# A change to a kernel

A Trainium2 kernel in Tile for eight cores. Each change is traced through the code before it is run; then its result is given, and at the end why.

## The inputs

From the reference program:

~~~python
kernel_name = 'mk_hybrid_d1_jaxref_r8_787530'
~~~

The reference program's inputs, by name, type and shape, before any split over the cores:

~~~text
L0_attn_a_x: bfloat16 [8, 256, 128]
L0_attn_a_w_qkv: bfloat16 [3072, 128]
L0_attn_a_w_out: bfloat16 [128, 1024]
L0_attn_a_rel_bias: bfloat16 [255, 16]
L0_attn_b_w_kv_down: bfloat16 [128, 128]
L0_attn_b_w_kv_up: bfloat16 [128, 2048]
L0_attn_b_w_q: bfloat16 [128, 1024]
L0_attn_b_w_out: bfloat16 [1024, 128]
L0_ffn_Wr: bfloat16 [128, 8]
L0_ffn_br: bfloat16 [8]
L0_ffn_ln_g: bfloat16 [128]
L0_ffn_ln_b: bfloat16 [128]
L0_ffn_W1: bfloat16 [8, 128, 512]
L0_ffn_b1: bfloat16 [8, 512]
L0_ffn_W2: bfloat16 [8, 512, 128]
L0_ffn_b2: bfloat16 [8, 128]
~~~

## The kernel

This version passes the check below.

~~~python
import concourse.bass as bass
from concourse import mybir
from concourse.masks import make_identity
F32 = mybir.dt.float32
BF16 = mybir.dt.bfloat16
U32 = mybir.dt.uint32
ALU = mybir.AluOpType
AF = mybir.ActivationFunctionType
AX = mybir.AxisListType
EPS = 1e-5
SUM_LO, SUM_HI = 1e-20, 1e25
def input_shard_spec():
    return {"L0_attn_a_x": (("core_a", "core_b", "hbm"), None, None)}
def kernel(tc, ins, outs):
    nc = tc.nc
    out = outs[0]
    with tc.sbuf_pool(name="const", bufs=1) as cp, tc.sbuf_pool(name="work", bufs=2) as wp, tc.psum_pool(
        name="big", bufs=4
    ) as pb, tc.psum_pool(name="small", bufs=2) as ps, tc.tile_pool(name="dram", bufs=1, space=bass.MemoryType.DRAM) as dp:
        nc.scalar.preload_act_table_set("natural_log_exp_and_others")
        warm = cp.tile([128, 512], BF16, name="warm")
        nc.vector.memset(warm[:], 0.0)
        xb = cp.tile([128, 2, 128], BF16, name="xb")
        nc.sync.dma_start(out=xb[:], in_=ins["L0_attn_a_x"][0].rearrange("(t p) c -> p t c", p=128))
        hk = cp.tile([128, 256, 16], BF16, name="hk")
        rb = ins["L0_attn_a_rel_bias"][:, :]
        pad = dp.tile([383, 16], BF16, name="pad")
        nc.scalar.dma_start(out=pad[0:255, :], in_=rb)
        nc.scalar.dma_start(out=pad[255:383, :], in_=rb[254:255, :].to_broadcast([128, 16]))
        pa = pad[:, :]
        wqkv = cp.tile([128, 3, 8, 128], BF16, name="wqkv")
        wsrc = ins["L0_attn_a_w_qkv"][:, :].rearrange("(d s hh h) c -> hh d s h c", s=3, hh=2, h=8)
        for hh in range(2):
            nc.sync.dma_start(out=wqkv[hh * 64 : hh * 64 + 64, 0:2], in_=wsrc[hh][:, 0:2])
        hsrc = bass.AP(pa.tensor, pa.offset + 128 * 16, [[16, 128], [1, 128 * 16]])
        nc.sync.dma_start(out=hk[:, 128:256].rearrange("p m h -> p (m h)"), in_=hsrc)
        for hh in range(2):
            nc.sync.dma_start(out=wqkv[hh * 64 : hh * 64 + 64, 2:3], in_=wsrc[hh][:, 2:3])
        w1 = cp.tile([128, 8, 512], BF16, name="w1")
        nc.sync.dma_start(out=w1[:], in_=ins["L0_ffn_W1"][:, :, :].rearrange("e d f -> d e f"))
        hsrc = bass.AP(pa.tensor, pa.offset, [[16, 128], [1, 128 * 16]])
        nc.sync.dma_start(out=hk[:, 0:128].rearrange("p m h -> p (m h)"), in_=hsrc)
        ident = cp.tile([128, 128], BF16, name="ident")
        make_identity(nc, ident[:])
        va = cp.tile([128, 2, 16, 65], BF16, name="va")
        nc.gpsimd.memset(va[:, :, :, 64:65], 1.0)
        b1 = cp.tile([128, 512], BF16, name="b1")
        nc.gpsimd.memset(b1[:], 0.0)
        b1l = cp.tile([128, 512], BF16, name="b1l")
        nc.gpsimd.memset(b1l[:], 0.0)
        b2 = cp.tile([128, 128], BF16, name="b2")
        nc.gpsimd.memset(b2[:], 0.0)
        bsel = cp.tile([128, 255], BF16, name="bsel")
        nc.gpsimd.memset(bsel[:], 0.0)
        iota = cp.tile([128, 8], F32, name="iota")
        nc.gpsimd.iota(iota[:], pattern=[[1, 8]], base=0, channel_multiplier=0, allow_small_or_imprecise_dtypes=True)
        ohp = [cp.tile([128, 128], BF16, name=f"ohp{t}") for t in range(2)]
        for t in range(2):
            nc.gpsimd.memset(ohp[t][:], 0.0)
        cmask = cp.tile([128, 128], BF16, name="cmask")
        nc.gpsimd.memset(cmask[:], 0.0)
        nc.gpsimd.affine_select(
            out=cmask[:], in_=cmask[:], pattern=[[1, 128]], compare_op=ALU.is_ge, fill=-1e30, base=0, channel_multiplier=-1
        )
        vb = cp.tile([128, 2, 16, 65], BF16, name="vb")
        nc.gpsimd.memset(vb[:, :, :, 64:65], 1.0)
        flip8 = cp.tile([128, 128], BF16, name="flip8")
        nc.gpsimd.memset(flip8[:], 0.0)
        nc.gpsimd.affine_select(
            out=flip8[:], in_=flip8[:], pattern=[[1, 128]], compare_op=ALU.not_equal, fill=8.0, base=-127, channel_multiplier=1
        )
        ones = cp.tile([128, 128], BF16, name="ones")
        nc.gpsimd.memset(ones[:], 1.0)
        ident8 = cp.tile([128, 128], BF16, name="ident8")
        nc.sync.dma_start(out=bsel[:, 127:128], in_=ins["L0_ffn_ln_b"][:].unsqueeze(1))
        nc.sync.dma_start(out=b1l[0:8, :], in_=ins["L0_ffn_b1"][:, :])
        woa = cp.tile([128, 1024], BF16, name="woa")
        nc.sync.dma_start(out=woa[:], in_=ins["L0_attn_a_w_out"][:, :])
        wr = cp.tile([128, 8], BF16, name="wr")
        nc.sync.dma_start(out=wr[:], in_=ins["L0_ffn_Wr"][:, :])
        br = cp.tile([128, 8], BF16, name="br")
        brs = ins["L0_ffn_br"][:]
        nc.sync.dma_start(out=br[:], in_=bass.AP(brs.tensor, brs.offset, [[0, 128], [1, 8]]))
        gb = cp.tile([128, 1], BF16, name="gb")
        nc.sync.dma_start(out=gb[:], in_=ins["L0_ffn_ln_g"][:].unsqueeze(1))
        nc.sync.dma_start(out=b2[0:8, :], in_=ins["L0_ffn_b2"][:, :])
        w2 = cp.tile([128, 8, 4, 128], BF16, name="w2")
        nc.sync.dma_start(out=w2[:], in_=ins["L0_ffn_W2"][:, :, :].rearrange("e (p k) d -> p e k d", k=4))
        wkd = cp.tile([128, 128], BF16, name="wkd")
        nc.sync.dma_start(out=wkd[:], in_=ins["L0_attn_b_w_kv_down"][:, :])
        wku = cp.tile([128, 2048], BF16, name="wku")
        nc.sync.dma_start(out=wku[:], in_=ins["L0_attn_b_w_kv_up"][:, :])
        wqb = cp.tile([128, 1024], BF16, name="wqb")
        nc.sync.dma_start(out=wqb[:], in_=ins["L0_attn_b_w_q"][:, :])
        wob = cp.tile([128, 8, 128], BF16, name="wob")
        nc.sync.dma_start(out=wob[:], in_=ins["L0_attn_b_w_out"][:, :].rearrange("(k p) c -> p k c", k=8))
        wps = ps.tile([128, 512], F32, tag="s0", name="wps")
        for _ in range(9):
            nc.tensor.matmul(wps[:], warm[:, 0:128], warm[:], start=True, stop=True)
        gbf = cp.tile([128, 1], F32, name="gbf")
        nc.gpsimd.tensor_copy(gbf[:], gb[:])
        brf = cp.tile([128, 8], F32, name="brf")
        nc.gpsimd.tensor_copy(brf[:], br[:])
        def stats(x, t, n):
            st = wp.tile([128, 6], F32, tag=f"st{t}", name="st")
            nc.vector.bn_stats(st[:], x[:, t, :])
            mv = wp.tile([128, 2], F32, tag=f"mv{t}", name="mv")
            nc.vector.bn_aggr(mv[:], st[:])
            v = wp.tile([128, 2], F32, tag=f"v{t}", name="v")
            nc.vector.tensor_scalar(v[:, 0:1], mv[:, 1:2], EPS, None, ALU.add)
            if n > 1:
                nc.vector.tensor_scalar(v[:, 1:2], mv[:, 1:2], 1.0 + EPS, EPS * EPS, ALU.mult, ALU.add)
            ln = wp.tile([128, 2], F32, tag=f"ln{t}", name="ln")
            nc.scalar.activation(ln[:, 0:n], v[:, 0:n], AF.Ln)
            r = wp.tile([128, 2], F32, tag=f"r{t}", name="r")
            nc.scalar.activation(r[:, 0:n], ln[:, 0:n], AF.Exp, scale=-0.5)
            return mv, r
        def ln_T(x, t, dst):
            mv, r = stats(x, t, 1)
            z = wp.tile([128, 128], BF16, tag=f"z{t}", name="z")
            nc.vector.tensor_scalar(z[:], x[:, t, :], mv[:, 0:1], r[:, 0:1], ALU.subtract, ALU.mult)
            p = ps.tile([128, 128], BF16, tag=f"s{t}", name="zp")
            nc.tensor.transpose(p[:], z[:], ident[:])
            nc.vector.tensor_copy(dst, p[:])
        xanT = cp.tile([128, 256], BF16, name="xanT")
        for t in range(2):
            ln_T(xb, t, xanT[:, t * 128 : t * 128 + 128])
        nc.vector.tensor_scalar(ident8[:], ident[:], 8.0, None, ALU.mult)
        wT = cp.tile([128, 3, 8, 128], BF16, name="wT")
        def weights_T(s):
            for g in range(2):
                p = pb.tile([128, 4, 128], BF16, tag="b", name="wtp")
                for h in range(4):
                    nc.tensor.transpose(p[:, h, :], wqkv[:, s, g * 4 + h, :], ident[:])
                (nc.scalar.copy if g else nc.vector.tensor_copy)(wT[:, s, g * 4 : g * 4 + 4], p[:])
        weights_T(0)
        weights_T(1)
        woT = cp.tile([128, 8, 128], BF16, name="woT")
        def prep_wo():
            p = ps.tile([128, 8, 128], BF16, tag="s1", name="wop")
            wov = woa[:].rearrange("o (hh h d) -> o hh h d", hh=2, h=8)
            for h in range(8):
                for hh in range(2):
                    nc.tensor.transpose(p[hh * 64 : hh * 64 + 64, h, :], wov[:, hh, h, :], ident[:])
            nc.vector.tensor_copy(woT[:], p[:])
        def out_T(On, OT, g, t):
            p = ps.tile([128, 4, 128], BF16, tag=f"s{t}", name="otp")
            for k in range(4):
                a = (g * 4 + k) * 2
                nc.tensor.transpose(p[:, k, :], On[:, a : a + 2, :].rearrange("p a b -> p (a b)"), ident[:])
            nc.vector.tensor_copy(OT[:, g * 4 : g * 4 + 4], p[:])
        def attn_out(OT, woX, xin, xout, t):
            y = ps.tile([128, 128], F32, tag=f"s{t}", name="yp")
            for k in range(8):
                nc.tensor.matmul(y[:], OT[:, k, :], woX[:, k, :], start=(k == 0), stop=(k == 7))
            nc.vector.tensor_tensor(xout[:, t, :], y[:], xin[:, t, :], ALU.add)
        def norm_group(op, On, s0, n, inv):
            nc.vector.reciprocal(inv[:, s0 : s0 + n], op[:, 0:n, 64])
            nc.vector.tensor_tensor(
                On[:, s0 : s0 + n, :],
                op[:, 0:n, 0:64],
                inv[:, s0 : s0 + n].unsqueeze(2).to_broadcast([128, n, 64]),
                ALU.mult,
            )
        def safe_rows(sp, n, w):
            mx = wp.tile([128, n], F32, tag="smx", name="smx")
            nm = wp.tile([128, n], F32, tag="snm", name="snm")
            pr = wp.tile([128, n, 256], BF16, tag="spr", name="spr")
            for k in range(n):
                nc.vector.tensor_reduce(mx[:, k : k + 1], sp[k][:, 0:w], AX.X, ALU.max)
            nc.vector.tensor_scalar(nm[:], mx[:], -0.125, None, ALU.mult)
            for k in range(n):
                nc.scalar.activation(pr[:, k, 0:w], sp[k][:, 0:w], AF.Exp, bias=nm[:, k : k + 1], scale=0.125)
            tp = ps.tile([128, n, 2, 128], BF16, tag="s0", name="stp")
            for k in range(n):
                for jb in range(w // 128):
                    nc.tensor.transpose(tp[:, k, jb, :], pr[:, k, jb * 128 : jb * 128 + 128], ident[:])
            pt = wp.tile([128, n, 2, 128], BF16, tag="spt", name="spt")
            nc.vector.tensor_copy(pt[:, :, 0 : w // 128], tp[:, :, 0 : w // 128])
            return pt
        hb = hk[:]
        def bias_a(sp, hh, h0, t):
            for a in range(2):
                base = hb.offset + hh * 8 + h0 + a
                if t:
                    bias = bass.AP(hb.tensor, base + 127 * 16, [hb.ap[0], [128 * 16, 2], [-16, 128]])
                    nc.tensor.matmul(sp[:, a], ident8[:], bias, start=False, stop=(a == 1))
                else:
                    bias = bass.AP(hb.tensor, base + 255 * 16, [hb.ap[0], [-16, 128]])
                    nc.tensor.matmul(sp[:, a, 0], ident8[:], bias, start=False, stop=False)
                    bias = bass.AP(hb.tensor, base + 255 * 16, [hb.ap[0], [0, 128]])
                    nc.tensor.matmul(sp[:, a, 1], ident8[:], bias, start=False, stop=(a == 1))
        def rows_bias_a(sp, hh, h, t):
            if t:
                nc.tensor.matmul(sp[:, 0:256], flip8[:], hk[:, :, hh * 8 + h], start=True, stop=False)
            else:
                nc.tensor.matmul(sp[:, 0:128], flip8[:], hk[:, 128:256, hh * 8 + h], start=True, stop=False)
                bias = bass.AP(hb.tensor, hb.offset + hh * 8 + h + 255 * 16, [hb.ap[0], [0, 128]])
                nc.tensor.matmul(sp[:, 128:256], flip8[:], bias, start=False, stop=False)
        def mask_b(sp, hh, h0, t):
            w = sp.shape[1]
            nc.tensor.matmul(
                sp[:, :, t, :], ident[:], cmask[:].unsqueeze(1).to_broadcast([128, w, 128]), start=False, stop=True
            )
        def rows_mask_b(sp, hh, h, t):
            nc.tensor.matmul(sp[:, t * 128 : t * 128 + 128], cmask[:], ident[:], start=True, stop=False)
        def attend(q, k, v, nb, add, rows_add, t, inv, safe=False):
            OT = wp.tile([128, 8, 128], BF16, tag=f"OT{t}", name="OT")
            On = wp.tile([128, 16, 64], BF16, tag=f"On{t}", name="On")
            for h in range(8) if safe else ():
                sp = [pb.tile([128, 256], F32, tag="b", name="ssp") for _ in range(2)]
                for hh in range(2):
                    r = slice(hh * 64, hh * 64 + 64)
                    rows_add(sp[hh], hh, h, t)
                    for jb in range(nb):
                        blk = sp[hh][:, jb * 128 : jb * 128 + 128]
                        nc.tensor.matmul(blk, q(t)[r, h, :], k(jb)[r, h, :], start=False, stop=(jb == nb - 1))
                pt = safe_rows(sp, 2, nb * 128)
                op = ps.tile([128, 2, 65], F32, tag="s1", name="sop")
                for hh in range(2):
                    for jb in range(nb):
                        nc.tensor.matmul(
                            op[:, hh, :], pt[:, hh, jb], v[:, jb, h * 2 + hh, :], start=(jb == 0), stop=(jb == nb - 1)
                        )
                norm_group(op, On, h * 2, 2, inv)
                if h % 4 == 3:
                    out_T(On, OT, h // 4, t)
            w = 4 // nb
            for g in () if safe else range(8 // w):
                sp = [pb.tile([128, w, nb, 128], F32, tag="b", name="sp") for _ in range(2)]
                for a in range(w):
                    for jb in range(nb):
                        for hh in range(2):
                            r = slice(hh * 64, hh * 64 + 64)
                            nc.tensor.matmul(
                                sp[hh][:, a, jb, :],
                                k(jb)[r, g * w + a, :],
                                q(t)[r, g * w + a, :],
                                start=(a == 0 and jb == 0),
                                stop=False,
                            )
                pt = wp.tile([128, 2, w, nb, 128], BF16, tag=f"PT{t}", name="PT")
                for hh in range(2):
                    add(sp[hh], hh, g * w, t)
                    nc.scalar.activation(pt[:, hh], sp[hh][:], AF.Exp, scale=0.125)
                for a0 in range(0, w, 2):
                    op = ps.tile([128, 2, 2, 65], F32, tag=f"s{t}", name="op")
                    for a in range(2):
                        for hh in range(2):
                            for jb in range(nb):
                                nc.tensor.matmul(
                                    op[:, a, hh, :],
                                    pt[:, hh, a0 + a, jb, :],
                                    v[:, jb, (g * w + a0 + a) * 2 + hh, :],
                                    start=(jb == 0),
                                    stop=(jb == nb - 1),
                                )
                    norm_group(op[:].rearrange("p a h c -> p (a h) c"), On, (g * w + a0) * 2, 4, inv)
                if (g * w + w) % 4 == 0:
                    out_T(On, OT, (g * w + w) // 4 - 1, t)
            return OT
        aqT = cp.tile([128, 8, 256], BF16, name="aqT")
        akT = cp.tile([128, 8, 256], BF16, name="akT")
        inv = cp.tile([128, 2, 2, 16], F32, name="inv")
        def attn_a_proj(xnT):
            for hp in range(4):
                for s, dst in ((0, aqT), (1, akT)):
                    p = pb.tile([128, 2, 256], F32, tag="b", name="qkp")
                    for j in range(2):
                        nc.tensor.matmul(p[:, j, :], wT[:, s, hp * 2 + j, :], xnT[:], start=True, stop=True)
                    (nc.vector.tensor_copy if s else nc.scalar.copy)(dst[:, hp * 2 : hp * 2 + 2, :], p[:])
            weights_T(2)
            for g in range(2):
                for t in range(2):
                    p = ps.tile([128, 8, 64], F32, tag=f"s{t}", name="vp")
                    nc.tensor.matmul(
                        p[:].rearrange("p a b -> p (a b)"),
                        xnT[:, t * 128 : t * 128 + 128],
                        wT[:, 2, g * 4 : g * 4 + 4, :].rearrange("p a b -> p (a b)"),
                        start=True,
                        stop=True,
                    )
                    (nc.scalar.copy if t else nc.vector.tensor_copy)(va[:, t, g * 8 : g * 8 + 8, 0:64], p[:])
        def attn_a(xin, xout, t, safe=False, prep=None):
            OT = attend(
                lambda t: aqT[:, :, t * 128 : t * 128 + 128],
                lambda t: akT[:, :, t * 128 : t * 128 + 128],
                va, 2, bias_a, rows_bias_a, t, inv[:, 0, t], safe,
            )
            if prep:
                prep()
            attn_out(OT, woT, xin, xout, t)
        bqT = [cp.tile([128, 8, 128], BF16, name=f"bqT{t}") for t in range(2)]
        bkT = [cp.tile([128, 8, 128], BF16, name=f"bkT{t}") for t in range(2)]
        def attn_b_proj(xin, t):
            xnT = wp.tile([128, 128], BF16, tag=f"bxnT{t}", name="xnT")
            ln_T(xin, t, xnT[:])
            p = ps.tile([128, 128], F32, tag=f"s{t}", name="lp")
            nc.tensor.matmul(p[:], wkd[:], xnT[:], start=True, stop=True)
            latT = wp.tile([128, 128], BF16, tag=f"latT{t}", name="latT")
            nc.vector.tensor_copy(latT[:], p[:])
            for dst, w, src, eng in ((bqT, wqb, xnT, nc.scalar.copy), (bkT, wku, latT, nc.vector.tensor_copy)):
                for g in range(2):
                    p = ps.tile([128, 4, 128], F32, tag=f"s{t}", name="qkp")
                    for j in range(4):
                        k = g * 4 + j
                        nc.tensor.matmul(p[:, j, :], w[:, k * 128 : k * 128 + 128], src[:], start=True, stop=True)
                    eng(dst[t][:, g * 4 : g * 4 + 4, :], p[:])
            for g in range(2):
                p = ps.tile([128, 8, 64], F32, tag=f"s{t}", name="vp")
                nc.tensor.matmul(
                    p[:].rearrange("p a b -> p (a b)"),
                    latT[:],
                    wku[:, 1024 + g * 512 : 1024 + g * 512 + 512],
                    start=True,
                    stop=True,
                )
                (nc.scalar.copy if g else nc.vector.tensor_copy)(vb[:, t, g * 8 : g * 8 + 8, 0:64], p[:])
        def attn_b(xin, xout, t, safe=False):
            OT = attend(lambda t: bqT[t], lambda t: bkT[t], vb, t + 1, mask_b, rows_mask_b, t, inv[:, 1, t], safe)
            attn_out(OT, wob, xin, xout, t)
        def ffn_route(xin, t):
            mv, r = stats(xin, t, 2)
            z = wp.tile([128, 128], BF16, tag=f"z{t}", name="z")
            nc.vector.tensor_scalar(z[:], xin[:, t, :], mv[:, 0:1], None, ALU.subtract)
            p = ps.tile([128, 128], BF16, tag=f"s{t}", name="zp")
            nc.tensor.transpose(p[:], z[:], ident[:])
            zT = wp.tile([128, 128], BF16, tag=f"zT{t}", name="zT")
            nc.vector.tensor_copy(zT[:], p[:])
            lp = ps.tile([128, 8], F32, tag=f"s{t}", name="lgp")
            nc.tensor.matmul(lp[:], zT[:], wr[:], start=True, stop=True)
            lg = wp.tile([128, 8], F32, tag=f"lg{t}", name="lg")
            nc.vector.scalar_tensor_tensor(lg[:], lp[:], r[:, 0:1], brf[:], ALU.mult, ALU.add)
            mx = wp.tile([128, 8], F32, tag=f"mx{t}", name="mx")
            nc.vector.max(mx[:], lg[:])
            ix = wp.tile([128, 8], U32, tag=f"ix{t}", name="ix")
            nc.vector.max_index(ix[:], mx[:], lg[:])
            ohr = wp.tile([128, 8], BF16, tag=f"ohr{t}", name="ohr")
            nc.vector.scalar_tensor_tensor(
                ohr[:], iota[:], ix[:, 0:1], r[:, 1:2].to_broadcast([128, 8]), ALU.is_equal, ALU.mult
            )
            xnT = wp.tile([128, 128], BF16, tag=f"fxnT{t}", name="fxnT")
            nc.scalar.activation(xnT[:], zT[:], AF.Copy, scale=gbf[:, 0:1])
            xm = wp.tile([128, 8, 128], BF16, tag=f"xm{t}", name="xm")
            for g in range(2):
                mp = ps.tile([128, 4, 128], BF16, tag=f"s{t}", name="mp")
                for e in range(4):
                    nc.tensor.transpose(mp[:, e, :], ohr[:, g * 4 + e : g * 4 + e + 1].to_broadcast([128, 128]), ident[:])
                nc.vector.tensor_tensor(
                    xm[:, g * 4 : g * 4 + 4, :], mp[:], xnT[:].unsqueeze(1).to_broadcast([128, 4, 128]), ALU.mult
                )
            oh = ohp[t]
            nc.vector.tensor_scalar(oh[:, 0:8], iota[:], ix[:, 0:1], None, ALU.is_equal)
            p = ps.tile([128, 128], BF16, tag=f"s{t}", name="ohp")
            nc.tensor.transpose(p[:], oh[:], ident[:])
            ohT = wp.tile([128, 128], BF16, tag=f"ohT{t}", name="ohT")
            nc.vector.tensor_copy(ohT[:], p[:])
            ld = wp.tile([128, 8], F32, tag=f"ld{t}", name="ld")
            nc.vector.tensor_scalar(ld[:], lg[:], mx[:, 0:1], None, ALU.subtract)
            le = wp.tile([128, 8], F32, tag=f"le{t}", name="le")
            gs = wp.tile([128, 1], F32, tag=f"gs{t}", name="gs")
            nc.scalar.activation(le[:], ld[:], AF.Exp, accum_out=gs[:])
            gate = wp.tile([128, 1], F32, tag=f"gate{t}", name="gate")
            nc.vector.reciprocal(gate[:], gs[:])
            return xm, ohT, oh, gate
        def ffn_mlp(xin, xout, t, routed):
            xm, ohT, oh, gate = routed
            hT = wp.tile([128, 4, 128], BF16, tag=f"hT{t}", name="hT")
            for k0 in (0, 2):
                hp = ps.tile([128, 2, 128], F32, tag=f"s{t}", name="hp")
                for e0 in (0, 4):
                    for k in range(2):
                        for e in range(e0, e0 + 4):
                            nc.tensor.matmul(
                                hp[:, k, :],
                                w1[:, e, :].rearrange("d (p k) -> d p k", k=4)[:, :, k0 + k],
                                xm[:, e, :],
                                start=(e == 0 and k == 0),
                                stop=False,
                            )
                for k in range(2):
                    nc.tensor.matmul(
                        hp[:, k, :],
                        b1[:].rearrange("e (p k) -> e p k", k=4)[:, :, k0 + k],
                        ohT[:],
                        start=False,
                        stop=(k == 1),
                    )
                nc.scalar.activation(hT[:, k0 : k0 + 2], hp[:], AF.Relu)
            zm = wp.tile([128, 8, 128], BF16, tag=f"zm{t}", name="zm")
            for g in range(2):
                zp = pb.tile([128, 4, 128], F32, tag="b", name="z2p")
                for k in range(4):
                    nc.tensor.matmul(zp[:], hT[:, k, :], w2[:, g * 4 : g * 4 + 4, k, :], start=(k == 0), stop=(k == 3))
                nc.vector.tensor_tensor(
                    zm[:, g * 4 : g * 4 + 4, :],
                    zp[:],
                    oh[:, g * 4 : g * 4 + 4].unsqueeze(2).to_broadcast([128, 4, 128]),
                    ALU.mult,
                )
            yp = ps.tile([128, 128], F32, tag=f"s{t}", name="yp")
            nc.tensor.matmul(yp[:], ohT[:], b2[:], start=True, stop=False)
            for e in range(8):
                nc.tensor.matmul(yp[:], ident[:], zm[:, e, :], start=False, stop=(e == 7))
            nc.vector.scalar_tensor_tensor(xout[:, t, :], yp[:], gate[:, 0:1], xin[:, t, :], ALU.mult, ALU.add)
        x1 = cp.tile([128, 2, 128], F32, name="x1")
        x2 = cp.tile([128, 2, 128], F32, name="x2")
        x3 = cp.tile([128, 2, 128], F32, name="x3")
        mine = cp.tile([128, 2, 128], BF16, name="mine")
        every = cp.tile([128, 8, 2, 128], BF16, name="every")
        def count_bad():
            cl = wp.tile([128, 64], F32, tag="cl", name="cl")
            rows = inv[:].rearrange("p k t h -> p (k t h)")
            nc.vector.tensor_scalar(cl[:], rows, 1.0 / SUM_HI, 1.0 / SUM_LO, ALU.max, ALU.min)
            bad = wp.tile([128, 64], BF16, tag="bad", name="bad")
            nc.vector.tensor_tensor(bad[:], cl[:], rows, ALU.not_equal)
            bc = ps.tile([128, 64], F32, tag="s1", name="bc")
            nc.tensor.matmul(bc[:], ones[:], bad[:], start=True, stop=True)
            nbad = cp.tile([128, 1], F32, name="nbad")
            nc.vector.tensor_reduce(nbad[:], bc[:], AX.X, ALU.add)
            flag = cp.tile([128, 1], mybir.dt.int32, name="flag")
            nc.vector.tensor_copy(flag[:], nbad[:])
            return flag
        def b1_shift():
            bp = pb.tile([128, 512], F32, tag="b", name="bp")
            nc.tensor.matmul(bp[:], ident[:], b1l[:], start=True, stop=False)
            for e in range(8):
                nc.tensor.matmul(bp[:], bsel[:, 127 - e : 255 - e], w1[:, e, :], start=False, stop=(e == 7))
            nc.scalar.copy(b1[0:8, :], bp[0:8, :])
        attn_a_proj(xanT)
        attn_a(xb, x1, 0, prep=prep_wo)
        r0 = ffn_route(x1, 0)
        attn_a(xb, x1, 1, prep=b1_shift)
        r1 = ffn_route(x1, 1)
        ffn_mlp(x1, x2, 0, r0)
        attn_b_proj(x2, 0)
        ffn_mlp(x1, x2, 1, r1)
        attn_b(x2, x3, 0)
        attn_b_proj(x2, 1)
        r0 = ffn_route(x3, 0)
        attn_b(x2, x3, 1)
        r1 = ffn_route(x3, 1)
        ffn_mlp(x3, mine, 0, r0)
        flag = count_bad()
        ffn_mlp(x3, mine, 1, r1)
        redo = nc.values_load(flag[0:1, 0:1], min_val=0, max_val=128 * 64)
        with tc.If(redo > 0, preferred_fallthrough_block=False):
            for t in range(2):
                attn_a(xb, x1, t, safe=True)
            for t in range(2):
                ffn_mlp(x1, x2, t, ffn_route(x1, t))
            for t in range(2):
                attn_b_proj(x2, t)
            for t in range(2):
                attn_b(x2, x3, t, safe=True)
            for t in range(2):
                ffn_mlp(x3, mine, t, ffn_route(x3, t))
        with tc.collective(replica_groups=[list(range(8))], shared_outs=[every[:]], sems=1) as cc:
            (recv,) = cc.sems
            cc.remote_dma_broadcast_einops(every[:], mine[:], remote_sem=recv, repeat="R p t c -> S p R t c")
            cc.wait_inc(recv, 16, acquire=[every[:]])
        for g, eng in ((0, nc.sync), (1, nc.scalar)):
            eng.dma_start(
                out=out[g * 4 : g * 4 + 4].rearrange("r (t p) c -> p (r t) c", p=128),
                in_=every[:, g * 4 : g * 4 + 4].rearrange("p r t c -> p (r t) c"),
            )
~~~

## The check

Each version is built for the chip and then run in the instruction-level simulator with its race detector on. The run must end, and the outputs must be finite and agree with the reference within bounds. A version can fail by a data race, a semaphore race, a deadlock, NaN or inf, wrong values, a read of memory that it has not written, or a refusal by the build. The simulator fills memory that was never written with NaN and refuses most reads of bytes that still belong to an earlier tile. Tile gives a tile its slot at its first write; tiles of one tag take their slots in the order in which the code first writes them, while other ready work may be reordered; a deadlock over slots is found when the kernel is built. The race detector takes semaphore waits and drains, with what follows from them, as order. Queue order serves between TensorE's matmuls and transposes, except in the row-tile case below; on another engine it does not order a compute instruction's write after an earlier compute instruction's read, whatever the distance. It also counts as data races, when nothing orders them, two engines on one PSUM bank and 32-partition quadrant, reads included; two matmuls from different row tiles of one tiling mode into one bank and quadrant; and two Pool instructions in which different Q7 cores both read or both write the same 16 partitions, the cores being counted from each operand's start partition. A wait on an engine's compute instruction covers its earlier compute instructions. Most reads of SBUF or PSUM bytes last written under another tensor's name are refused, padding included.

## Change 1, to the kernel above

~~~diff
--- before.py
+++ after.py
@@ -8,7 +8,8 @@
 AF = mybir.ActivationFunctionType
 AX = mybir.AxisListType
 EPS = 1e-5
-SUM_LO, SUM_HI = 1e-20, 1e25
+SUM_LO, SUM_HI = 1e-15, 1e25
+BIAS_LO, BIAS_HI = 1e-13, 1e13
 def input_shard_spec():
     return {"L0_attn_a_x": (("core_a", "core_b", "hbm"), None, None)}
 def kernel(tc, ins, outs):
@@ -22,24 +23,15 @@
         nc.vector.memset(warm[:], 0.0)
         xb = cp.tile([128, 2, 128], BF16, name="xb")
         nc.sync.dma_start(out=xb[:], in_=ins["L0_attn_a_x"][0].rearrange("(t p) c -> p t c", p=128))
-        hk = cp.tile([128, 256, 16], BF16, name="hk")
         rb = ins["L0_attn_a_rel_bias"][:, :]
-        pad = dp.tile([383, 16], BF16, name="pad")
-        nc.scalar.dma_start(out=pad[0:255, :], in_=rb)
-        nc.scalar.dma_start(out=pad[255:383, :], in_=rb[254:255, :].to_broadcast([128, 16]))
-        pa = pad[:, :]
+        rbs = cp.tile([128, 2, 16], BF16, name="rbs")
+        nc.scalar.dma_start(out=rbs[:], in_=bass.AP(rb.tensor, rb.offset, [[16, 128], [127 * 16, 2], [1, 16]]))
         wqkv = cp.tile([128, 3, 8, 128], BF16, name="wqkv")
         wsrc = ins["L0_attn_a_w_qkv"][:, :].rearrange("(d s hh h) c -> hh d s h c", s=3, hh=2, h=8)
         for hh in range(2):
             nc.sync.dma_start(out=wqkv[hh * 64 : hh * 64 + 64, 0:2], in_=wsrc[hh][:, 0:2])
-        hsrc = bass.AP(pa.tensor, pa.offset + 128 * 16, [[16, 128], [1, 128 * 16]])
-        nc.sync.dma_start(out=hk[:, 128:256].rearrange("p m h -> p (m h)"), in_=hsrc)
         for hh in range(2):
             nc.sync.dma_start(out=wqkv[hh * 64 : hh * 64 + 64, 2:3], in_=wsrc[hh][:, 2:3])
-        w1 = cp.tile([128, 8, 512], BF16, name="w1")
-        nc.sync.dma_start(out=w1[:], in_=ins["L0_ffn_W1"][:, :, :].rearrange("e d f -> d e f"))
-        hsrc = bass.AP(pa.tensor, pa.offset, [[16, 128], [1, 128 * 16]])
-        nc.sync.dma_start(out=hk[:, 0:128].rearrange("p m h -> p (m h)"), in_=hsrc)
         ident = cp.tile([128, 128], BF16, name="ident")
         make_identity(nc, ident[:])
         va = cp.tile([128, 2, 16, 65], BF16, name="va")
@@ -69,34 +61,61 @@
         nc.gpsimd.affine_select(
             out=flip8[:], in_=flip8[:], pattern=[[1, 128]], compare_op=ALU.not_equal, fill=8.0, base=-127, channel_multiplier=1
         )
+        eb = cp.tile([16, 383], BF16, name="eb")
+        nc.vector.memset(eb[:], 1.0)
         ones = cp.tile([128, 128], BF16, name="ones")
         nc.gpsimd.memset(ones[:], 1.0)
-        ident8 = cp.tile([128, 128], BF16, name="ident8")
-        nc.sync.dma_start(out=bsel[:, 127:128], in_=ins["L0_ffn_ln_b"][:].unsqueeze(1))
-        nc.sync.dma_start(out=b1l[0:8, :], in_=ins["L0_ffn_b1"][:, :])
+        hk = cp.tile([128, 16, 256], BF16, name="hk")
+        pad = dp.tile([16, 383], BF16, name="pad")
+        def bias_factors():
+            p = ps.tile([16, 2, 128], BF16, tag="s1", name="rbp")
+            for a in range(2):
+                nc.tensor.transpose(p[:, a, :], rbs[:, a, :], ident[:])
+            nrow = cp.tile([16, 1], F32, name="nrow")
+            nc.vector.tensor_scalar(nrow[:], p[:, 1, 127:128], -1.0, None, ALU.mult)
+            pa = p[:]
+            for a, first, n, dst in ((0, 127, 128, 255), (1, 126, 126, 129)):
+                back = bass.AP(pa.tensor, pa.offset + a * 128 + first, [pa.ap[0], [-1, n]])
+                nc.scalar.activation(eb[:, dst : dst + n], back, AF.Exp, bias=nrow[:])
+            nc.scalar.dma_start(out=pad[:, :], in_=eb[:])
+            pa = pad[:, :]
+            for h0 in (0, 4):
+                for hh in range(2):
+                    hs = hh * 8 + h0
+                    nc.sync.dma_start(
+                        out=hk[:, hs : hs + 4, :],
+                        in_=bass.AP(pa.tensor, pa.offset + hs * 383 + 127, [[-1, 128], [383, 4], [1, 256]]),
+                    )
+        def load_rest():
+            nc.sync.dma_start(out=woa[:], in_=ins["L0_attn_a_w_out"][:, :])
+            nc.sync.dma_start(out=w1[:], in_=ins["L0_ffn_W1"][:, :, :].rearrange("e d f -> d e f"))
+            nc.sync.dma_start(out=bsel[:, 127:128], in_=ins["L0_ffn_ln_b"][:].unsqueeze(1))
+            nc.sync.dma_start(out=b1l[0:8, :], in_=ins["L0_ffn_b1"][:, :])
+            nc.sync.dma_start(out=wr[:], in_=ins["L0_ffn_Wr"][:, :])
+            brs = ins["L0_ffn_br"][:]
+            nc.sync.dma_start(out=br[:], in_=bass.AP(brs.tensor, brs.offset, [[0, 128], [1, 8]]))
+            nc.sync.dma_start(out=gb[:], in_=ins["L0_ffn_ln_g"][:].unsqueeze(1))
+            nc.sync.dma_start(out=b2[0:8, :], in_=ins["L0_ffn_b2"][:, :])
+            nc.sync.dma_start(out=w2[:], in_=ins["L0_ffn_W2"][:, :, :].rearrange("e (p k) d -> p e k d", k=4))
+            nc.sync.dma_start(out=wkd[:], in_=ins["L0_attn_b_w_kv_down"][:, :])
+            nc.sync.dma_start(out=wku[:], in_=ins["L0_attn_b_w_kv_up"][:, :])
+            nc.sync.dma_start(out=wqb[:], in_=ins["L0_attn_b_w_q"][:, :])
+            nc.sync.dma_start(out=wob[:], in_=ins["L0_attn_b_w_out"][:, :].rearrange("(k p) c -> p k c", k=8))
         woa = cp.tile([128, 1024], BF16, name="woa")
-        nc.sync.dma_start(out=woa[:], in_=ins["L0_attn_a_w_out"][:, :])
+        w1 = cp.tile([128, 8, 512], BF16, name="w1")
         wr = cp.tile([128, 8], BF16, name="wr")
-        nc.sync.dma_start(out=wr[:], in_=ins["L0_ffn_Wr"][:, :])
         br = cp.tile([128, 8], BF16, name="br")
-        brs = ins["L0_ffn_br"][:]
-        nc.sync.dma_start(out=br[:], in_=bass.AP(brs.tensor, brs.offset, [[0, 128], [1, 8]]))
         gb = cp.tile([128, 1], BF16, name="gb")
-        nc.sync.dma_start(out=gb[:], in_=ins["L0_ffn_ln_g"][:].unsqueeze(1))
-        nc.sync.dma_start(out=b2[0:8, :], in_=ins["L0_ffn_b2"][:, :])
         w2 = cp.tile([128, 8, 4, 128], BF16, name="w2")
-        nc.sync.dma_start(out=w2[:], in_=ins["L0_ffn_W2"][:, :, :].rearrange("e (p k) d -> p e k d", k=4))
         wkd = cp.tile([128, 128], BF16, name="wkd")
-        nc.sync.dma_start(out=wkd[:], in_=ins["L0_attn_b_w_kv_down"][:, :])
         wku = cp.tile([128, 2048], BF16, name="wku")
-        nc.sync.dma_start(out=wku[:], in_=ins["L0_attn_b_w_kv_up"][:, :])
         wqb = cp.tile([128, 1024], BF16, name="wqb")
-        nc.sync.dma_start(out=wqb[:], in_=ins["L0_attn_b_w_q"][:, :])
         wob = cp.tile([128, 8, 128], BF16, name="wob")
-        nc.sync.dma_start(out=wob[:], in_=ins["L0_attn_b_w_out"][:, :].rearrange("(k p) c -> p k c", k=8))
         wps = ps.tile([128, 512], F32, tag="s0", name="wps")
         for _ in range(9):
             nc.tensor.matmul(wps[:], warm[:, 0:128], warm[:], start=True, stop=True)
+        bias_factors()
+        load_rest()
         gbf = cp.tile([128, 1], F32, name="gbf")
         nc.gpsimd.tensor_copy(gbf[:], gb[:])
         brf = cp.tile([128, 8], F32, name="brf")
@@ -125,7 +144,6 @@
         xanT = cp.tile([128, 256], BF16, name="xanT")
         for t in range(2):
             ln_T(xb, t, xanT[:, t * 128 : t * 128 + 128])
-        nc.vector.tensor_scalar(ident8[:], ident[:], 8.0, None, ALU.mult)
         wT = cp.tile([128, 3, 8, 128], BF16, name="wT")
         def weights_T(s):
             for g in range(2):
@@ -178,33 +196,45 @@
             pt = wp.tile([128, n, 2, 128], BF16, tag="spt", name="spt")
             nc.vector.tensor_copy(pt[:, :, 0 : w // 128], tp[:, :, 0 : w // 128])
             return pt
-        hb = hk[:]
-        def bias_a(sp, hh, h0, t):
-            for a in range(2):
-                base = hb.offset + hh * 8 + h0 + a
-                if t:
-                    bias = bass.AP(hb.tensor, base + 127 * 16, [hb.ap[0], [128 * 16, 2], [-16, 128]])
-                    nc.tensor.matmul(sp[:, a], ident8[:], bias, start=False, stop=(a == 1))
-                else:
-                    bias = bass.AP(hb.tensor, base + 255 * 16, [hb.ap[0], [-16, 128]])
-                    nc.tensor.matmul(sp[:, a, 0], ident8[:], bias, start=False, stop=False)
-                    bias = bass.AP(hb.tensor, base + 255 * 16, [hb.ap[0], [0, 128]])
-                    nc.tensor.matmul(sp[:, a, 1], ident8[:], bias, start=False, stop=(a == 1))
+        def bias_a(pt, hh, h0, t):
+            hs = hh * 8 + h0
+            if t:
+                nc.vector.tensor_tensor(pt[:, :, 0], pt[:, :, 0], hk[:, hs : hs + 2, 128:256], ALU.mult)
+                nc.vector.tensor_tensor(pt[:, :, 1], pt[:, :, 1], hk[:, hs : hs + 2, 0:128], ALU.mult)
+            else:
+                nc.vector.tensor_tensor(pt[:, :, 0], pt[:, :, 0], hk[:, hs : hs + 2, 0:128], ALU.mult)
         def rows_bias_a(sp, hh, h, t):
+            hr = hraw[0][:]
             if t:
-                nc.tensor.matmul(sp[:, 0:256], flip8[:], hk[:, :, hh * 8 + h], start=True, stop=False)
+                nc.tensor.matmul(sp[:, 0:256], flip8[:], hr[:, :, hh * 8 + h], start=True, stop=False)
             else:
-                nc.tensor.matmul(sp[:, 0:128], flip8[:], hk[:, 128:256, hh * 8 + h], start=True, stop=False)
-                bias = bass.AP(hb.tensor, hb.offset + hh * 8 + h + 255 * 16, [hb.ap[0], [0, 128]])
+                nc.tensor.matmul(sp[:, 0:128], flip8[:], hr[:, 128:256, hh * 8 + h], start=True, stop=False)
+                bias = bass.AP(hr.tensor, hr.offset + hh * 8 + h + 255 * 16, [hr.ap[0], [0, 128]])
                 nc.tensor.matmul(sp[:, 128:256], flip8[:], bias, start=False, stop=False)
-        def mask_b(sp, hh, h0, t):
-            w = sp.shape[1]
-            nc.tensor.matmul(
-                sp[:, :, t, :], ident[:], cmask[:].unsqueeze(1).to_broadcast([128, w, 128]), start=False, stop=True
+        hraw = []
+        def load_raw_bias():
+            hr = cp.tile([128, 256, 16], BF16, name="hr")
+            praw = dp.tile([383, 16], BF16, name="praw")
+            nc.sync.dma_start(out=praw[0:255, :], in_=rb)
+            nc.sync.dma_start(out=praw[255:383, :], in_=rb[254:255, :].to_broadcast([128, 16]))
+            pa = praw[:, :]
+            src = bass.AP(pa.tensor, pa.offset, [[16, 128], [1, 256 * 16]])
+            nc.sync.dma_start(out=hr[:].rearrange("p m h -> p (m h)"), in_=src)
+            hraw.append(hr)
+        def mask_b(pt, hh, h0, t):
+            diag = pt[:, :, t, :]
+            nc.gpsimd.affine_select(
+                out=diag,
+                in_=diag,
+                pattern=[[0, pt.shape[1]], [1, 128]],
+                compare_op=ALU.is_ge,
+                fill=0.0,
+                base=0,
+                channel_multiplier=-1,
             )
         def rows_mask_b(sp, hh, h, t):
             nc.tensor.matmul(sp[:, t * 128 : t * 128 + 128], cmask[:], ident[:], start=True, stop=False)
-        def attend(q, k, v, nb, add, rows_add, t, inv, safe=False):
+        def attend(q, k, v, nb, weigh, rows_add, t, inv, safe=False):
             OT = wp.tile([128, 8, 128], BF16, tag=f"OT{t}", name="OT")
             On = wp.tile([128, 16, 64], BF16, tag=f"On{t}", name="On")
             for h in range(8) if safe else ():
@@ -237,12 +267,12 @@
                                 k(jb)[r, g * w + a, :],
                                 q(t)[r, g * w + a, :],
                                 start=(a == 0 and jb == 0),
-                                stop=False,
+                                stop=(a == w - 1 and jb == nb - 1),
                             )
-                pt = wp.tile([128, 2, w, nb, 128], BF16, tag=f"PT{t}", name="PT")
+                pt = [wp.tile([128, w, nb, 128], BF16, tag=f"PT{t}{hh}", name="PT") for hh in range(2)]
                 for hh in range(2):
-                    add(sp[hh], hh, g * w, t)
-                    nc.scalar.activation(pt[:, hh], sp[hh][:], AF.Exp, scale=0.125)
+                    nc.scalar.activation(pt[hh][:], sp[hh][:], AF.Exp, scale=0.125)
+                    weigh(pt[hh], hh, g * w, t)
                 for a0 in range(0, w, 2):
                     op = ps.tile([128, 2, 2, 65], F32, tag=f"s{t}", name="op")
                     for a in range(2):
@@ -250,7 +280,7 @@
                             for jb in range(nb):
                                 nc.tensor.matmul(
                                     op[:, a, hh, :],
-                                    pt[:, hh, a0 + a, jb, :],
+                                    pt[hh][:, a0 + a, jb, :],
                                     v[:, jb, (g * w + a0 + a) * 2 + hh, :],
                                     start=(jb == 0),
                                     stop=(jb == nb - 1),
@@ -412,9 +442,14 @@
             cl = wp.tile([128, 64], F32, tag="cl", name="cl")
             rows = inv[:].rearrange("p k t h -> p (k t h)")
             nc.vector.tensor_scalar(cl[:], rows, 1.0 / SUM_HI, 1.0 / SUM_LO, ALU.max, ALU.min)
-            bad = wp.tile([128, 64], BF16, tag="bad", name="bad")
-            nc.vector.tensor_tensor(bad[:], cl[:], rows, ALU.not_equal)
-            bc = ps.tile([128, 64], F32, tag="s1", name="bc")
+            bad = wp.tile([128, 65], BF16, tag="bad", name="bad")
+            nc.gpsimd.memset(bad[:], 0.0)
+            nc.vector.tensor_tensor(bad[:, 0:64], cl[:], rows, ALU.not_equal)
+            cb = wp.tile([16, 254], BF16, tag="cb", name="cb")
+            nc.vector.tensor_scalar(cb[:], eb[:, 129:383], BIAS_LO, BIAS_HI, ALU.max, ALU.min)
+            nc.vector.tensor_tensor(cb[:], cb[:], eb[:, 129:383], ALU.not_equal)
+            nc.vector.tensor_reduce(bad[0:16, 64:65], cb[:], AX.X, ALU.max)
+            bc = ps.tile([128, 65], F32, tag="s1", name="bc")
             nc.tensor.matmul(bc[:], ones[:], bad[:], start=True, stop=True)
             nbad = cp.tile([128, 1], F32, name="nbad")
             nc.vector.tensor_reduce(nbad[:], bc[:], AX.X, ALU.add)
@@ -443,8 +478,9 @@
         ffn_mlp(x3, mine, 0, r0)
         flag = count_bad()
         ffn_mlp(x3, mine, 1, r1)
-        redo = nc.values_load(flag[0:1, 0:1], min_val=0, max_val=128 * 64)
+        redo = nc.values_load(flag[0:1, 0:1], min_val=0, max_val=128 * 65)
         with tc.If(redo > 0, preferred_fallthrough_block=False):
+            load_raw_bias()
             for t in range(2):
                 attn_a(xb, x1, t, safe=True)
             for t in range(2):
~~~

### Trace

1. The hunks in order, without judgement.
- Constants: `SUM_LO` goes from 1e-20 to 1e-15; `BIAS_LO, BIAS_HI` are new.
- Loads: the old `hk` and the `[383, 16]` `pad` go; `rbs` [128, 2, 16] arrives on the scalar queue; `w1` moves.
- `ident8` goes; `eb` [16, 383], `hk` [128, 16, 256] and DRAM `pad` [16, 383] come, with `bias_factors` (PSUM tag `s1`) and `load_rest`.
- `bias_a` and `mask_b` now change `pt` in SBUF after the Exp, and no longer add into `sp`.
- `rows_bias_a` reads `hraw[0]`, filled by `load_raw_bias` through `hr` and DRAM `praw`.
- `attend`: the last score matmul carries `stop`; `pt` becomes two tiles with tags `PT{t}{hh}`.
- `count_bad`: `bad` is [128, 65], `cb` [16, 254], `bc` [128, 65]; `max_val` becomes 128 * 65; the If calls `load_raw_bias()`.

2. `rbs`: the source is `[[16, 128], [127 * 16, 2], [1, 16]]`, so `rbs[p, 0] = rb[p]` and `rbs[p, 1] = rb[127 + p]`. The last row is 127 + 127 = 254, the last of 255 rows. It is in bounds and fills the tile.

3. `bias_factors` in PSUM. Each transpose takes [128, 16] to [16, 128] bf16 at byte 0 or 256 of its partition. The Trainium skill's PSUM page says that a 2-byte transpose writes aligned pairs correctly for unit step, even runs and 4-byte starts; 128 elements at 0 and 256 meet this. The second transpose clears written bits, but nothing accumulates here. `p[:, 1, 127:128]` starts at byte 510, a legal 2-byte read, and `nrow` is an SBUF F32 output. `ident` comes from `make_identity` before the call.

4. Does the reversal give the right indices? For a = 0, `first` 127, n 128, dst 255: `eb[255 + j]` is exp(rb[127 - j] - rb[254]), so j = 0 is row 127 and j = 127 is row 0. For a = 1, first 126, n 126, dst 129: `eb[129 + j]` takes row 253 - j, ending at row 128. So `eb[i]` is row 382 - i throughout, and columns 0 to 128 hold 1.0 from the memset, which is exp(rb[254] - rb[254]). All 383 columns are written before the DMA reads them. Different engines write `eb` (DVE, then ACT), and Tile tracks that overlap.

5. DRAM: `pad[:, :]` is written whole. The read is `offset + hs*383 + 127` with `[[-1, 128], [383, 4], [1, 256]]`. Element (k, h, m) is `pad[hs + h, 127 - k + m]`; the column spans 0 (k = 127, m = 0) to 382 (k = 0, m = 255). In bounds for every row. The negative step sits on the DRAM side; the destination partitions come from dim 0. Can the dependency on `pad` be missed because of the sign? The start element of every read, for example 127 at hs = 0 and 12*383 + 127 at hs = 12, already lies in the whole-tile write, so any interval form meets it. `hs` takes 0, 8, 4, 12, four heads each: all 16 heads of `hk` are filled.

6. Values in `bias_a`. `hk[k, h, m]` is row 382 - (127 - k + m) = 255 + k - m. The old t = 1 code gave key block jb row k + 127 + 128*jb - q. New jb = 0 uses m = 128 + q: row 127 + k - q. New jb = 1 uses m = q: row 255 + k - q. Both equal the old, with clamping at 254 through the ones. At t = 0, jb = 0 uses m = q: 255 + k - q, as before; jb = 1 was always row 254, factor 1, so skipping it is right. Subtracting rb[254] is constant per head and cancels in the normalisation. Head index `hh * 8 + g * 2` matches the old `hh * 8 + h0 + a`. Shapes are [128, 2, 128] on all three operands, each starting at partition 0.

7. `mask_b`: the pattern value is q - k; it keeps q >= k and else writes 0.0. `cmask` held -1e30 where q < k, so the same entries vanish. `diag` is [128, w, 128], with w = 4 at t = 0 and 2 at t = 1, matching `[[0, w], [1, 128]]`. The operand is SBUF bf16, so GpSimd may touch it; each Q7 core keeps its own 16 partitions. At t = 1 block jb = 0 is wholly earlier keys, needing no mask.

8. PSUM flags in `attend`. `sp` is 512 F32 = one bank; `start` falls only on a = 0, jb = 0. The later blocks find their bits clear and overwrite, and no second add follows now. The two hh row tiles write separate `sp` tiles, so separate banks. The stop falls on the last matmul; the skill's PSUM page says that `last_mm` has no observable effect. The Exp reads blocks all of which were written.

9. Slots: old `PT{t}` held 2 KiB per buffer; two 1 KiB tags replace it. SBUF growth is mostly `hr` at 8 KiB, with `cb`, `eb` and `rbs` small. The large constants come to about 100 KiB and the work pool to about 60 KiB, well below the 208 KiB usable. PSUM tags keep 4 + 2 + 2 banks; `rbp` is the first `s1` tile and is released after ACT and DVE read it.

10. Can the queues lock? Sync's `hk` DMAs wait for `pad`, which waits for ACT, which waits for the `rbs` transposes, which need only the scalar-queue `rbs` load and `ident`. None needs anything from `load_rest`. The `load_rest` tiles exist when it is called; `bsel`, `b1l` and `b2` were memset earlier, and `gbf` and `brf` read `gb` and `br` after their loads. No cycle.

11. `count_bad`: the `bad` memset on Pool covers 65 columns, DVE then writes 0:64 and rows 0 to 15 of column 64. `cb` clamps `eb[:, 129:383]`, 254 wide, and the in-place comparison has identical input and output. In-range values pass through unchanged, so the flag stays 0 for moderate biases. `tensor_reduce` writes bf16; could a low-precision check refuse it? The operator is `ALU.max` over 0 and 1, which accumulates no rounding; a check on sums would not concern it, though the builder's exact rule is not printed. The maximum count is 128*64 + 16, below 128*65.

12. The safe branch: `load_raw_bias` runs before `rows_bias_a` looks up `hraw[0]`. `praw` rows 0 to 254 and 255 to 382 are written; the read reaches 127 + 255 = 382. `hr[p, m]` is the old `hk` layout. No printed line still uses `ident8` or `hb`.

13. Accuracy: the factors and the products are rounded to bf16, as the probabilities already were, a small relative change in each weight. The drawn biases are not shown; outside 1e-13 to 1e13 the safe branch takes over.

14. Weighing: no fault was met. The riskiest access is the reversed Hankel read of `pad`, closed by `offset + hs * 383 + 127` spanning columns 0 to 382 exactly and by the row identity 255 + k - m. The residual doubts are the builder's view of the bf16 max reduction and of the negative DRAM step. A pass is expected.

Verdict before the run: it passes the check (chance of passing: 77 in 100).

### Result

The version was refused by the build.

~~~text
ValueError: I-187: neuron-cc cannot compile the DMA traced at kernel.py:98. Its source access pattern on pad_158 is [[-1, 128], [383, 4], [1, 256]] ([step, count] in elements, after Bass reshaped it to match the other side), starting at element 127. Dim 0 has a step of -1, and only a later dim may step backwards through DRAM. Issue one DMA for each step of dim 0, or copy in forward order and reorder afterwards (a matmul with a flipped identity reverses the partitions of finite values).
~~~

## Trying a fix

The build refuses the DMA that fills `hk`. Its source on `pad` is `[[-1, 128], [383, 4], [1, 256]]` from element 127, the offset `hs * 383 + 127` at `hs` = 0. Dim 0 walks the 128 partitions backwards through DRAM, and the message allows a negative step only in a later dim. Change 1 set this off by storing `eb`, and so `pad`, in reverse: column i holds row 382 - i, which forces column 127 - k + m for partition k. A repair must let k step forward and still yield rows 127 + k - q and 255 + k - q. Storing row i at column i gives `hk[k, h, m]` = row k + m, so the reversal moves to `bias_a`, at m = 127 - q or 255 - q in SBUF. The clamp columns become 254 to 382, so the slices in `count_bad` move to 0:254.

~~~diff
--- before.py
+++ after.py
@@ -74,8 +74,6 @@
             nrow = cp.tile([16, 1], F32, name="nrow")
             nc.vector.tensor_scalar(nrow[:], p[:, 1, 127:128], -1.0, None, ALU.mult)
-            pa = p[:]
-            for a, first, n, dst in ((0, 127, 128, 255), (1, 126, 126, 129)):
-                back = bass.AP(pa.tensor, pa.offset + a * 128 + first, [pa.ap[0], [-1, n]])
-                nc.scalar.activation(eb[:, dst : dst + n], back, AF.Exp, bias=nrow[:])
+            for a, first, n, dst in ((0, 0, 128, 0), (1, 1, 126, 128)):
+                nc.scalar.activation(eb[:, dst : dst + n], p[:, a, first : first + n], AF.Exp, bias=nrow[:])
             nc.scalar.dma_start(out=pad[:, :], in_=eb[:])
             pa = pad[:, :]
@@ -85,5 +83,5 @@
                     nc.sync.dma_start(
                         out=hk[:, hs : hs + 4, :],
-                        in_=bass.AP(pa.tensor, pa.offset + hs * 383 + 127, [[-1, 128], [383, 4], [1, 256]]),
+                        in_=bass.AP(pa.tensor, pa.offset + hs * 383, [[1, 128], [383, 4], [1, 256]]),
                     )
         def load_rest():
@@ -198,10 +196,13 @@
             return pt
         def bias_a(pt, hh, h0, t):
-            hs = hh * 8 + h0
+            hb = hk[:]
+            base = hb.offset + (hh * 8 + h0) * 256
+            far = bass.AP(hb.tensor, base + 255, [hb.ap[0], [256, 2], [-1, 128]])
             if t:
-                nc.vector.tensor_tensor(pt[:, :, 0], pt[:, :, 0], hk[:, hs : hs + 2, 128:256], ALU.mult)
-                nc.vector.tensor_tensor(pt[:, :, 1], pt[:, :, 1], hk[:, hs : hs + 2, 0:128], ALU.mult)
+                near = bass.AP(hb.tensor, base + 127, [hb.ap[0], [256, 2], [-1, 128]])
+                nc.vector.tensor_tensor(pt[:, :, 0], pt[:, :, 0], near, ALU.mult)
+                nc.vector.tensor_tensor(pt[:, :, 1], pt[:, :, 1], far, ALU.mult)
             else:
-                nc.vector.tensor_tensor(pt[:, :, 0], pt[:, :, 0], hk[:, hs : hs + 2, 0:128], ALU.mult)
+                nc.vector.tensor_tensor(pt[:, :, 0], pt[:, :, 0], far, ALU.mult)
         def rows_bias_a(sp, hh, h, t):
             hr = hraw[0][:]
@@ -447,6 +448,6 @@
             nc.vector.tensor_tensor(bad[:, 0:64], cl[:], rows, ALU.not_equal)
             cb = wp.tile([16, 254], BF16, tag="cb", name="cb")
-            nc.vector.tensor_scalar(cb[:], eb[:, 129:383], BIAS_LO, BIAS_HI, ALU.max, ALU.min)
-            nc.vector.tensor_tensor(cb[:], cb[:], eb[:, 129:383], ALU.not_equal)
+            nc.vector.tensor_scalar(cb[:], eb[:, 0:254], BIAS_LO, BIAS_HI, ALU.max, ALU.min)
+            nc.vector.tensor_tensor(cb[:], cb[:], eb[:, 0:254], ALU.not_equal)
             nc.vector.tensor_reduce(bad[0:16, 64:65], cb[:], AX.X, ALU.max)
             bc = ps.tile([128, 65], F32, tag="s1", name="bc")
~~~

Every DRAM step of the `hk` loads is now positive, and the last column read is 127 + 255 = 382, inside `pad`. Exp writes columns 0 to 253 and the memset leaves 1.0 in 254 to 382. The backward free-dim reads in `bias_a` stay within each head's 256 columns, as the old matmul operand's did within `hk`. No tile grows. The remaining risk is a fault hidden by the early refusal, such as the bf16 max reduction or the raw-bias loads under the If. Chance of passing: 80 in 100.

The patched version passed the check.

The run confirms that the forward loads of `hk` build and the outputs agree; it was not run on a chip. The patch cures the fault for the check and gives up nothing of the change. Whether the run took the If branch is not shown. "A repair must let k step forward" is too strong: the message also offers one DMA for each step of dim 0, or a reversal of the partitions afterwards.

## Why change 1 failed

The rule that decides the case comes from the message: in a DMA, a DRAM access pattern may step backwards only in a later dim, never in dim 0. Being in bounds does not help, because the refusal is about the sign of one step. Before the change both loads of `hk` stepped forward through `pad` in every dim, and the backward steps stood in later dims of the matmul operands in `bias_a`, outside any DMA.

On a chip. The build refuses this version, so no program exists and nothing reaches a chip.

The trace in hindsight. Step 5 is where the forecast went wrong. It checked that columns 0 to 382 are in bounds, and asked only whether dependency tracking could miss a negative step. It noted "The negative step sits on the DRAM side; the destination partitions come from dim 0" and took that as enough, never asking whether a DMA may step backwards in the dim that feeds the partitions. Step 14 named "the negative DRAM step" as a doubt but still closed it by bounds and the row identity. The starting kernel gave a clue: its negative steps, such as `[hb.ap[0], [-16, 128]]`, are later dims of a matmul operand, and its `pad` loads step `[16, 128]` forward. None supports a backward dim 0 in a DMA. The index arithmetic of steps 4 and 6 stands. The bf16 `ALU.max` reduce doubted in step 11 was not what the build refused: the patched version keeps it and passes.

To carry over. When a change adds a hand-built DMA pattern with a negative step, check which dim carries it: by this message, a DRAM source may step backwards only in a later dim, however well its bounds work out. A reversal can instead go into a later dim of an engine operand.
